# A change to a kernel

A Trainium2 kernel in Tile. Each change is traced through the code before it is run; then its result is given, and at the end why.

## The kernel

This version passes the check below. Parts that the changes do not touch are left out, as marked.

~~~python
from contextlib import ExitStack
import concourse.bass as bass
import concourse.tile as tile
from concourse import mybir
from concourse._compat import with_exitstack
F32 = mybir.dt.float32
I32 = mybir.dt.int32
AF = mybir.ActivationFunctionType
ALU = mybir.AluOpType
AX = mybir.AxisListType
P = 128
NEG = -9000000000000000.0
# ... lines 13 to 33 left out
):
    nc = tc.nc
    B, F, N = xT.shape
    NG, L = adj.shape[3], adj.shape[4]
    H, DH = 16, 32
    C = F // P
    HL = P // DH
    NT = N // P
    BM = B * NG
    S = 2 * NG
    W = H * S
    ND = NG - 1
    WD = H * 2 * ND
    R = P // HL
    HN = (N - NG) // 2
    SCALE = float(1.0 / DH**0.5)
    PSUM = bass.MemoryType.PSUM
    DRAM = bass.MemoryType.DRAM
    const = ctx.enter_context(tc.tile_pool(name="const", bufs=1))
    dram = ctx.enter_context(tc.tile_pool(name="dram", bufs=1, space=DRAM))
    late = ctx.enter_context(tc.tile_pool(name="late", bufs=1))
    load = ctx.enter_context(tc.tile_pool(name="load", bufs=2))
    sfp = ctx.enter_context(tc.tile_pool(name="sfp", bufs=3))
# ... lines 57 to 64 stand in the diff
    qw = const.tile([P, C, B], F32, name="qw")
    qwD = const.tile([P, 2, B], F32, name="qwD")
    wb_sb = const.tile([P, L], F32, name="wb_sb")
    bb_sb = const.tile([P, 1], F32, name="bb_sb")
    kvn = const.tile([P, C, BM], F32, name="kvn")
    near = [const.tile([P, C, WD], F32, tag=f"g{i}", name=f"g{i}") for i in range(2)]
    own = const.tile([P, HL - 1, 2], F32, name="own")
    cq_d = dram.tile([B, H, 2, NG], F32, name="cq_d")
    EARLY = 5
    parts_of = ((0, EARLY), (EARLY, B))
    vw_d = [dram.tile([2, C, (hi - lo) * NG, P], F32, name=f"vw_d{lo}") for lo, hi in parts_of]
    bd_d = [dram.tile([C, hi - lo, 32, HL + 1, DH], F32, name=f"bd_d{lo}") for lo, hi in parts_of]
    g_d = dram.tile([C * C, P, B - 2, WD // C], F32, name="g_d")
    nz_d = dram.tile([B, N], F32, name="nz_d")
    xs, xns, rss, adjs, nzs, sfs, cqs, gs, vds, ves = [{} for _ in range(10)]
    adds, fulls, wts, outs, held, conds, prods = {}, {}, {}, [], [None] * 3, {}, {}
    sums, parts, done = {}, {}, {}
    ksums, fsums, terms, weighs, smalls, cqD, nzD, outsum, outt, whole = [{} for _ in range(10)]
    def behind(one, other):
        if other is not None:
            info = mybir.DependencyInfo(mybir.DependencyClass.Sync, mybir.DependencyReason.DATA)
            tc.add_manual_dep(one.ins, other.ins.name, info, reason="loads in turn")
    def load_x(b, ks=range(C), ins=None):
        if ks[0] == 0:
            if b % 4 == 3:
                t = late.tile([P, B, HL, 2, ND], F32, tag="st", name=f"x{b}").rearrange("p b h d m -> p (b h d m)")
                xs[b] = t[:, : C * N].rearrange("p (c n) -> p c n", c=C)
            else:
                xs[b] = load.tile([P, C, N], F32, tag=f"x{b % 4}", name=f"x{b}", bufs=1)
        at = slice(ks[0], ks[-1] + 1)
        behind(nc.sync.dma_start(xs[b][:, at], xT[b].rearrange("(c p) n -> p c n", p=P)[:, at]), ins)
    def load_xn(b, h, ins=None, js=slice(0, 2)):
        if js.start == 0:
            xns[b, h] = load.tile([P, 2, F], F32, tag="xn", name=f"xn{b}_{h}")
        rows = xn[b].rearrange("(p h j) f -> p h j f", h=2, j=2)[:, h]
        behind(nc.sync.dma_start(xns[b, h][:, js], rows[:, js]), ins)
    def load_adj(b, h, ins=None, ts=slice(0, 2)):
        if ts.start == 0:
            adjs[b, h] = load.tile([P, 2, S * L], I32, tag="adj", name=f"adj{b}_{h}", bufs=3)
        a = adj[b, h * 2 * P : (h + 1) * 2 * P].rearrange("(t p) d m l -> p t (d m l)", p=P)
        behind(nc.sync.dma_start(adjs[b, h][:, ts], a[:, ts]), ins)
    def load_cq(b, ins=None):
        cqs[b] = load.tile([P, 2, HL, S], F32, tag="cq", name=f"cq{b}")
        for p in range(2):
            behind(nc.sync.dma_start(
                cqs[b][bass.ts(p, P // 2)].rearrange("p c h m -> p (c h m)"),
                cq_d[b : b + 1, bass.ts(p, H // 2)].rearrange("b h d m -> b (h d m)").partition_broadcast(P // 2),
            ), ins if p == 0 else None)
    def load_keys(b, ks=range(C), ins=None):
        if ks[0] == 0:
            gs[b] = const.tile([P, C, WD], F32, tag=f"g{b % 2}", name=f"g{b}", bufs=1)
        src = g_d[:, :, b - 2]
        at = slice(C * ks[0], C * (ks[-1] + 1))
        to = gs[b].rearrange("p c (a w) -> p (c a) w", a=C)[:, at]
        behind(nc.sync.dma_start(to, src.rearrange("x p w -> p x w")[:, at]), ins)
    def load_values(b, ins=None, home=None):
        pool, tag = home or (gp, "vd")
        vds[b] = pool.tile([P, 2, HL + 1, DH], F32, tag=tag, name=f"vd{b}", bufs=1)
        for a in range(HL):
            of = bd_d[b >= EARLY][a // 2 * 2 : a // 2 * 2 + 2, b if b < EARLY else b - EARLY]
            behind(nc.sync.dma_start(
                vds[b][bass.ts(a, R)].rearrange("p c j g -> p c (j g)"), of.rearrange("c r j g -> r c (j g)")
# ... lines 127 to 137 left out
    def apart(b, home=None):
        pool, tag = home or (gp, "ve")
        ves[b] = pool.tile([P, 2, HL - 1, 2, DH], F32, tag=tag, name=f"ve{b}", bufs=1)
        for c in range(2):
            nc.gpsimd.tensor_mul(
                ves[b][:, c], vds[b][:, c, 1:HL].unsqueeze(2).to_broadcast([P, HL - 1, 2, DH]),
                own.unsqueeze(3).to_broadcast([P, HL - 1, 2, DH]),
            )
    def blocks(n):
# ... lines 147 to 149 left out
        for e in range(HL):
            for i in range(2):
                j = (e * S) // 32 + i
                for d in range(2):
                    lo = max(e * S + d * NG, 32 * j)
                    hi = min(e * S + (d + 1) * NG, 32 * j + 32)
                    if lo < hi:
                        m, r = lo - e * S - d * NG, lo - 32 * j
                        found.append((bb[:, r : r + hi - lo, j], vv[d, :, m : m + hi - lo, e]))
        return found
    def spill(n, queue=nc.sync):
        for _ in range(n):
            queue.dma_start(*copies.pop(0))
# ... lines 163 to 170 left out
    def store_nz(b):
        nc.sync.dma_start(nz_d[b].rearrange("(p j) -> p j", j=4), rss.pop((b, "flag")))
    def load_nz(b, ins=None):
        nzs[b] = load.tile([P, N], F32, tag="nz", name=f"nz{b}")
        behind(nc.sync.dma_start(nzs[b], nz_d[b : b + 1].partition_broadcast(P)), ins)
    def row_sums(b):
        t = rss[b] = load.tile([P, 2, F], F32, tag="xn", name=f"rx{b}")[:, 0]
        nc.gpsimd.tensor_add(t, xs[b][:, 0], xs[b][:, 1])
# ... lines 179 to 185 stand in the diff
        nc.vector.tensor_scalar(nzs[b], ps[:, :N], 0.0, None, ALU.not_equal)
    def weight_sums():
        (a11, a12), (a21, a22) = [[ws_v[:, 2 * j : 2 * j + 2, bass.ts(i, F // 2)] for j in range(2)] for i in range(2)]
        s1, s2, s3, s4 = (ws_s[:, i] for i in range(4))
        nc.gpsimd.tensor_add(s1, a21, a22)
# ... lines 191 to 193 left out
    def half(l):
        return slice(NG + l * HN, NG + (l + 1) * HN)
    def x_block(b, j, l):
        return xs[b][:, 2 * j : 2 * j + 2, half(l)]
    def x_sum(b, n):
        if b > 0:
            t = xsum.tile([P, 2, HN], F32, tag=f"t{n}", name=f"t{b}_{n}")
        else:
            if n == 1:
                held[0] = sfp.tile([P, C, N], F32, tag="sf", name="t0")
            t = held[0][:, n - 1, : 2 * HN].rearrange("p (k n) -> p k n", k=2)
        sums[b, n] = t
        one, two = {
# ... lines 207 to 211 left out
        done["xsum"] = nc.gpsimd.tensor_sub(t, one, two)
    def product(b, n):
# ... lines 214 to 218 left out
            5: (0, lambda: sums[b, 1]),
            6: (1, lambda: sums[b, 2]),
            7: (2, lambda: sums[b, 3]),
        }[n]
        x = x()
# ... lines 224 to 230 stand in the diff
                    at = i * P + a * P // 2
                    if isinstance(w, tuple):
                        lhs = ws_v[:, 2 * w[1] + k, bass.ds(w[0] * F // 2 + at, P // 2)]
                    else:
                        lhs = ws_s[:, w, k, bass.ds(at, P // 2)]
                    to = parts[b, home][bass.ts(a, P // 2)]
                    nc.tensor.matmul(
                        to[:, bass.ts(i, HN)], lhs, x[:, k], start=first and i + k == 0,
                        stop=last and i + k == 2, skip_group_check=True,
                    )
                    if last and i + k == 2:
                        nc.tensor.matmul(
                            to[:, 2 * HN :], lhs, x[:, k, : 512 - 2 * HN], start=False, stop=True, skip_group_check=True
                        )
    def partial(b, f, l):
        to = block(b, f, l)
        for i in range(2):
            done["partial"] = nc.vector.scalar_tensor_tensor(
                to[:, i], nzs[b][:, half(l)], qw[:, 2 * f + i, b : b + 1], parts[b, "a"][:, bass.ts(i, HN)],
                ALU.mult, ALU.add,
            )
    def block(b, f, l):
        return sfs[b][:, 2 * f : 2 * f + 2, half(l)]
    def joined(b, key, f, l):
        done["joined"] = nc.vector.tensor_add(
            block(b, f, l), parts[b, key][:, : 2 * HN].rearrange("p (i n) -> p i n", i=2), block(b, f, l)
# ... lines 257 to 260 left out
    def mask_mul(b, h, labels=range(11)):
        a = adjs[b, h].rearrange("p t (m l) -> p (t m) l", l=L)
        if labels[0] == 0:
            prods[b, h] = (msk if h == 0 or b == 0 else xsum).tile(
                [P, 2 * S, L + 1], F32, tag="prod", name=f"prod{b}_{h}", bufs=1
# ... lines 266 to 273 left out
    def mask_count(b, h):
        a = adjs[b, h]
        cond = msk.tile([P, 2 * S], F32, tag="cond", name=f"cond{b}_{h}")
        done["count"] = nc.vector.tensor_reduce(cond, a.rearrange("p t (m l) -> p (t m) l", l=L), AX.X, ALU.add)
        nc.gpsimd.tensor_scalar(prods[b, h][:, :, L], cond, 0.0, NEG, ALU.is_le, ALU.mult)
    def mask_sum(b, h):
        add = conds[b, h] = msk.tile([P, 2 * S], F32, tag="add", name=f"add{b}_{h}")
        done["masks"] = nc.vector.tensor_reduce(add, prods.pop((b, h)), AX.X, ALU.add)
        adds[b, h] = msk.tile([P, HL, S], F32, tag=f"both{h}", name=f"both{b}_{h}")
    def mask_spread(b, h, quarters=range(4)):
        add = conds[b, h]
        for a in quarters:
            p, u = bass.ts(a // 2, P // 2), a % 2
            done["spread"] = nc.scalar.copy(
                adds[b, h][p].rearrange("p (t u) m -> p t u m", u=2)[:, :, u],
                add[bass.ts(u, P // 2)].rearrange("p (t m) -> p t m", t=2),
            )
# ... lines 291 to 294 left out
    def key_sum(b, n, engine=nc.gpsimd):
# ... lines 296 to 298 left out
        elif n < 3:
            ksums[b, n] = xsum.tile([P, 2, 2, WD // HL], F32, tag=f"k{n}", name=f"k{b}_{n}")
        to, one, two = {
# ... lines 302 to 306 left out
        done["ksum"] = engine.tensor_sub(to, one, two)
    def feat_sum(b, n, engine=nc.gpsimd):
        if n < 4:
            fsums[b, n] = xsum.tile([P, 2, N // 2], F32, tag=f"f{n}", name=f"f{b}_{n}")
# ... lines 311 to 313 left out
        to, one, two = {
# ... lines 315 to 318 left out
        done["fsum"] = engine.tensor_sub(to, one, two)
    def pair(name, n):
        return ps_s.tile([P, HL, N // 2], F32, tag=f"s{n % 2}", name=name, bufs=1)
    def wide(t):
        return t[:, :, : HL * S]
    def score_terms(slot, of, keys, ks, first=0, groups=range(4)):
        for g in groups:
            for k in ks:
                for p in range(2):
                    nc.tensor.matmul(
                        slot(g)[bass.ts(p, P // 2), : HL * S].rearrange("p (h m) -> p h m", m=NG)[:, :, 1:],
                        of(k)[:, bass.ds(first + g * P // 2, P // 2)],
                        keys(k, p).rearrange("p (h m) -> p h m", m=ND),
                        start=False, stop=k == ks[-1], skip_group_check=True,
                    )
    def score_product(b, n):
        of, keys, to = {
# ... lines 336 to 343 left out
        score_terms(lambda g: terms[b, to][:, g], lambda k: of[:, k], lambda k, q: keys[:, k, q], range(2))
# ... lines 345 to 348 left out
    def split(t):
        return t.rearrange("p g (h m) -> p g h m", m=S)
# ... lines 351 to 353 left out
    def seed_d(b):
        terms[b, "d"] = pair(f"ps_d{b}", b + 1)
        nc.scalar.activation(split(wide(terms[b, "d"])), by_node(b, 0), AF.Copy)
    def seed_c(b):
        terms[b, "c"] = accs.tile([P, HL, N // 2], F32, tag="c", name=f"ps_c{b}")
        nc.scalar.activation(wide(terms[b, "c"]), cqD[b].unsqueeze(1).to_broadcast([P, HL, HL * S]), AF.Copy)
    def full_block(b, c, l):
        t = (msk, xsum)[c].tile([P, 2 * S, L + 1], F32, tag="prod", name=f"full{b}_{c}{l}", bufs=1)
        t = whole[c, l] = t.rearrange("p m l -> p (m l)")[:, : HL * HL * S].rearrange("p (g w) -> p g w", g=HL)
        nc.gpsimd.tensor_add(split(t), cqs[b][:, c].unsqueeze(1).to_broadcast([P, HL, HL, S]), by_node(b, l))
    def seed_block(b, c, l, tiles):
        terms[c, l] = tiles
        n = HL // len(tiles)
        for i, t in enumerate(tiles):
# ... lines 368 to 374 left out
    def weigh_plain(b, c, l, i=0):
# ... lines 376 to 380 left out
        mx = soft.tile([P, n, per // HL], F32, tag="mx", name=f"mx{b}_{c}{l}{i}")
        nc.vector.tensor_reduce(mx, f, AX.X, ALU.max)
        at = weighs[b, c, l][:, bass.ts(i, n)]
# ... lines 384 to 387 left out
    def total_part(b, c, l, i):
        f = weighs[b, c, l][:, bass.ts(i, 2)].rearrange("p g (h m) -> p (g h) m", m=NG)
        sm = soft.tile([P, per // 2], F32, tag="sm", name=f"sm{b}_{c}{l}{i}")
        smalls[i] = terms[c, l][i][:, 0, bass.ds(HL * S, per // 2)] if i else sm
        nc.vector.tensor_reduce(sm, f, AX.X, ALU.add)
        nc.vector.reciprocal(smalls[i], sm)
    def normal_part(b, c, l, i, engine):
        f = weighs[b, c, l][:, bass.ts(i, 2)].rearrange("p g (h m) -> p (g h) m", m=NG)
        engine.tensor_mul(f, f, smalls.pop(i).unsqueeze(2).to_broadcast([P, per // 2, NG]))
# ... lines 397 to 400 left out
    def key_bias(b):
        cqD[b] = msk.tile([P, HL * S], F32, tag="cqD", name=f"cqD{b}", bufs=1)
        c0, c1 = (cqs[b][:, c].rearrange("p h m -> p (h m)") for c in range(2))
        nc.gpsimd.tensor_sub(cqD[b], c1, c0)
    def new_block(b, c, l):
        t = weighs[b, c, l] = soft.tile([P, HL, HL * S], F32, tag="w", name=f"w{b}_{c}{l}", bufs=4)
        return t
    def taken(b, c, l, ins=None):
        behind(nc.scalar.activation(new_block(b, c, l), wide(terms[b, "a"]), AF.Copy), ins)
    def masked(b, c, l):
        t = split(weighs[b, c, l])
        done["masked"] = nc.gpsimd.tensor_add(t, t, by_node(b, l))
    def lowered(b, c, l):
        done["lowered"] = nc.vector.tensor_add(
            split(new_block(b, c, l)), split(wide(terms[b, "a"])), by_node(b, l)
        )
    def joined_with(b, key, c, l):
        t = weighs[b, c, l]
        done["mixed"] = nc.vector.tensor_add(t, wide(terms[b, key]), t)
    def heads(t):
        return t.rearrange("p g (h m) -> p (g h) m", m=NG)
    per = HL * H // 2
    def weigh(b, c, l, engine=None):
        f = heads(weighs[b, c, l])
        if engine is None:
            mx = terms[b + (c < l), "d"][:, 2 * c + l, bass.ds(HL * S, per)]
        else:
            mx = soft.tile([P, per], F32, tag="mx", name=f"mx{b}_{c}{l}")
# ... lines 429 to 433 left out
    def total(b, c, l):
        sm = smalls[b, c, l] = soft.tile([P, per], F32, tag="sm", name=f"sm{b}_{c}{l}")
        nc.vector.tensor_reduce(sm, heads(weighs[b, c, l]), AX.X, ALU.add)
        done["sum"] = nc.vector.reciprocal(sm, sm)
    def normal(b, c, l):
        f = heads(weighs[b, c, l])
        done["normal"] = nc.gpsimd.tensor_mul(
            f, f, smalls.pop((b, c, l)).unsqueeze(2).to_broadcast([P, per, NG])
        )
    def turn(b, c, l):
        if b not in wts:
            wts[b] = work.tile([P, 2, 2, W], F32, tag="wt", name=f"wt{b}")
        done["turn"] = nc.vector.transpose(wts[b][:, c, l], weighs.pop((b, c, l)).rearrange("p g w -> p (g w)"))
    def new_outs(b, homes=None):
        homes = homes or ((accs, "f0"), (accs, "f1"), (accs, "c"))
        tiles = [
            pool.tile([P, 1 + (tag[0] != "f"), 512], F32, tag=tag, name=f"ps_o{b}_{tag}", bufs=1) for pool, tag in homes
# ... lines 451 to 457 left out
    def attend(b, spans=((0, 0, 2 * HL), (1, 0, 2 * HL)), banks=range(HL)):
        ve = ves[b].rearrange("p c j i g -> p c (j i g)")
        pairs, ones = ((1, 2, 1), (5, 2, 3)), ((0, 1, 0), (3, 1, 2), (4, 1, 2), (7, 1, 4))
        runs = (ones, spans[:1]), (pairs, spans), (ones, spans[1:])
        for c, lo, hi, at, n, j in [(*span, *of) for group, those in runs for span in those for of in group]:
            for a in banks:
                r = bass.ts(a, R)
                nc.tensor.matmul(
                    outsum[b][a][bass.ds(at // 2 * DH, n * DH), bass.ds(c * N // 2 + lo * R, (hi - lo) * R)].rearrange(
                        "p (n r) -> p n r", r=R
                    ),
                    ve[r, c, bass.ds((at - 1) * DH, n * DH)] if 0 < j < HL else vds[b][r, c, j],
                    wts[b][r, c].rearrange("p l (g w) -> p (l g) w", g=HL)[:, lo:hi, bass.ts(j, 32)],
                    start=False, stop=n == 1 + (c == 0), skip_group_check=True,
# ... lines 472 to 474 left out
    def finish(b, a):
        if b not in outt:
            outt[b] = work.tile([P, C, N], F32, tag="o", name=f"o{b}", bufs=1)
# ... lines 478 to 481 left out
    def relieve(b, a):
        if b not in outt:
            outt[b] = work.tile([P, C, N], F32, tag="o", name=f"o{b}", bufs=1)
        to = spread_out(outt[b], a)
        nc.scalar.activation(to, outsum[b][a].rearrange("p (c n r) -> p c n r", c=2, r=R), AF.Relu)
    def residual(b, a):
        to = spread_out(outt[b], a)
        nc.gpsimd.tensor_add(to, to, spread_out(xs[b], a))
    def end(b, p, c, engine, us=slice(0, 2)):
        to, of = (
            t[:, 2 * p + c].rearrange("p (n u r) -> p u n r", u=2, r=R)[:, us] for t in (outt[b], xs[b])
        )
        ps = ends[b][p][:, us, bass.ts(c, N // 2)].rearrange("p u (n r) -> p u n r", r=R)
        if engine is nc.vector:
            for u in range(us.stop - us.start):
                nc.vector.scalar_tensor_tensor(to[:, u], ps[:, u], 0.0, of[:, u], ALU.max, ALU.add)
        elif engine is nc.scalar:
            nc.scalar.activation(to, ps, AF.Relu)
        else:
            engine.tensor_add(to, to, of)
    def add_rows(b, p, c, engine):
        to = outt[b][:, 2 * p + c]
        engine.tensor_add(to, to, xs[b][:, 2 * p + c])
    def store(b, cs, ins=None):
        for c in cs:
            behind(nc.sync.dma_start(out[b, bass.ts(c, P)], outt[b][:, c]), ins)
    def feed_a(b):
        t, _ = parts[b] = [accs.tile([P, 512], F32, tag=f"f{i}", name=f"ps_f{b}_{i}") for i in range(2)]
        for i in range(2):
            nc.scalar.activation(t[:, bass.ts(i, HN)], nzs[b][:, half(0)], AF.Copy, scale=qw[:, 2 + i, b : b + 1])
    def feed_d(b):
        for i in range(2):
            nc.scalar.activation(
                parts[b][1][:, bass.ts(i, HN)], nzs[b][:, half(0)], AF.Copy, scale=qwD[:, i, b : b + 1]
            )
    def flag_difference(b):
        nzD[b] = xsum.tile([P, HN], F32, tag="nzD", name=f"nzD{b}")
        nc.gpsimd.tensor_sub(nzD[b], nzs[b][:, half(1)], nzs[b][:, half(0)])
    def feed_c(b):
        for i in range(2):
            nc.scalar.activation(parts[b][1][:, bass.ts(i, HN)], nzD[b], AF.Copy, scale=qw[:, 2 + i, b : b + 1])
    def feed(b, j):
        return parts[b][j][:, : 2 * HN].rearrange("p (i n) -> p i n", i=2)
    def self_product(b, n):
# ... lines 526 to 535 left out
        for i in range(2):
            for k in range(2):
                for a in range(2):
                    at = i * P + a * P // 2
                    if isinstance(w, tuple):
                        lhs = ws_v[:, 2 * w[1] + k, bass.ds(w[0] * F // 2 + at, P // 2)]
                    else:
                        lhs = ws_s[:, w, k, bass.ds(at, P // 2)]
                    nc.tensor.matmul(
                        parts[b][n in (2, 3, 5)][bass.ts(a, P // 2), bass.ts(i, HN)], lhs, x[:, k],
                        start=False, stop=k == 1, skip_group_check=True,
                    )
    def self_sum(b, n):
        if n < 4:
            sums[b, n] = xsum.tile([P, 2, HN], F32, tag=f"t{n}", name=f"t{b}_{n}")
        to, one, two = {
# ... lines 552 to 556 left out
        done["xsum"] = nc.gpsimd.tensor_sub(to, one, two)
    def self_copy(b, f, l):
        done["copied"] = nc.scalar.activation(block(b, f, l), feed(b, 0), AF.Copy)
    def self_join(b, f, l):
        done["joined"] = nc.vector.tensor_add(block(b, f, l), feed(b, 1), block(b, f, l))
    def self_lift(b):
        for i in range(2):
            done["lift"] = nc.vector.scalar_tensor_tensor(
# ... lines 565 to 571 stand in the diff
        kvT = sp.tile([P, C, BM], F32, name="kvT")
        q_sb = sp.tile([P, C, B], F32, name="q_sb")
        sel = sp.tile([P, B], F32, name="sel")
        bs_sb = sp.tile([P, C], F32, name="bs_sb")
        bk_sb = sp.tile([P, 2, C], F32, name="bk_sb")
        bq_sb = sp.tile([P, 2, C], F32, name="bq_sb")
        bqw = sp.tile([P, 2, C], F32, name="bqw")
        bqbd = sp.tile([P, 2, C, DH], F32, name="bqbd")
        ones = sp.tile([P, P], F32, name="ones")
        br_sb = sp.tile([P, F], F32, name="br_sb")
        ws_q = load.tile([P, C, F], F32, tag="x2", name="ws_q", bufs=1)
        wk_sb = [sfp.tile([P, C, F], F32, tag="sf", name=f"wk{d}") for d in range(2)]
        kvD = sfp.tile([P, C, N], F32, tag="sf", name="kvD")[:, :, : B * ND]
        with tc.tile_pool(name="setup_k", bufs=1) as sk:
# ... lines 586 to 589 left out
            ps_q = ps_s.tile([P, 2, 512], F32, tag="s0", name="ps_q4", bufs=1)
            for a in range(HL):
                nc.vector.memset(ps_q[:, 0, bass.ts(a, F // HL)], 0.0)
            for c in range(C):
                nc.vector.memset(bqbd[:, :, c], 0.0)
            nc.gpsimd.memset(sel, 0.0)
            for k in range(C):
                nc.gpsimd.affine_select(
# ... lines 598 to 604 stand in the diff
                queue.dma_start(sb, src.rearrange("(c p) f -> p c f", p=P))
            def kv_rows(k):
                rows(xkv[:, k : k + 1], xkvT[bass.ts(k, P)])
            def weight_rows(k, queue):
                rows(ws_v[:, k : k + 1], wsT[bass.ts(k, P)], queue)
            for k in range(C - 1):
# ... lines 611 to 622 left out
            for d in range(2):
                rows(wq_sb[:, d], wq[d])
            nc.sync.dma_start(br_sb, b_row.partition_broadcast(P))
            load_x(0)
            nc.sync.dma_start(wb_sb, w_bias.partition_broadcast(P))
            load_adj(0, 0)
            nc.sync.dma_start(bq_sb, bq)
            nc.sync.dma_start(bb_sb, b_bias.partition_broadcast(P))
# ... lines 631 to 642 stand in the diff
                        kv_ps[fc][bass.ts(a, w), :BM], ws_v[:, k, bass.ds(fc * P + a * w, w)], xkv[:, k],
                        start=(k == 0), stop=(k == C - 1),
                    )
            for k in range(C - 1):
                for fc in range(C - (k == C - 2)):
                    kv_terms(fc, k, 2 * R)
            for k in range(C):
                nc.tensor.matmul(
                    ps_q[bass.ds(k * DH, B), 0], q_sb[:, k], ws_q[:, k], start=True, stop=True
                )
            ps_n = ps_s.tile([P, 2, 512], F32, tag="s1", name="ps_nk", bufs=1)[:, 0]
# ... lines 654 to 659 left out
            for c in range(C):
                for a in range(HL):
                    nc.tensor.matmul(
                        ps_q[bass.ts(a, R), 1, bass.ts(c, B)], q4[:, bass.ds(c * P + a * R, R)], sel, start=True, stop=True
                    )
            ps_w = ps_q[:, 1, : C * B].rearrange("p (c b) -> p c b", b=B)
            nc.scalar.copy(qw, ps_w)
            for fc, k in ((1, 3), (2, 3), (3, 2), (3, 3)):
                kv_terms(fc, k)
            for fc in range(C):
                qp = sk.tile([P, B, NG], F32, tag="qp", name=f"qp{fc}", bufs=4)
                engine = nc.gpsimd if fc else nc.vector
                engine.tensor_mul(
                    qp, nzk.rearrange("p (b m) -> p b m", m=NG),
                    (qw if fc else ps_w)[:, fc].unsqueeze(2).to_broadcast([P, B, NG]),
                )
                nc.vector.tensor_add(
                    kvn[:, fc], kv_ps[fc][:, :BM], qp.rearrange("p b m -> p (b m)")
# ... lines 678 to 684 stand in the diff
            nc.vector.tensor_sub(qwD, qw[:, :2], qw[:, 2:])
            weight_sums()
            row_sums(0)
# ... lines 688 to 694 stand in the diff
                        nc.tensor.matmul(
                            ps[bass.ts(a, R), : B * ND], wk_sb[d][:, k, bass.ds(jc * P + a * R, R)], kvD[:, k],
                            start=(k == 0), stop=(k == C - 1),
                        )
                if len(ks) == C:
                    key_end(d, jc)
            def key_end(d, jc):
                by = bk_sb[:, d, jc : jc + 1]
                nc.vector.tensor_scalar(khD[:, d * C + jc], of[d, jc][:, : B * ND], by, by, ALU.add, ALU.subtract)
            early = ps_s.tile([P, 2, 512], F32, tag="s0", name="ps_k", bufs=1)
            of = {(d, 0): early[:, d] for d in range(2)}
            def bias_terms(d, c):
                t = msk.tile([P, H * S], F32, tag="full", name=f"bqt{d}{c}")[:, :F]
                nc.vector.scalar_tensor_tensor(
                    t, wq_sb[:, d, c], 1.0, br_sb, ALU.mult, ALU.mult, accum_out=bqw[:, d, c : c + 1],
                )
            def biases():
                nc.vector.tensor_add(bqw, bqw, bq_sb)
                for hl in range(HL):
                    nc.scalar.activation(
                        bqbd[bass.ts(hl, DH), :, :, hl], bqw[bass.ts(hl, DH)], AF.Copy, scale=SCALE
# ... lines 716 to 722 stand in the diff
                        start=True, stop=True,
                    )
# ... lines 725 to 731 stand in the diff
                    nc.gpsimd.dma_start(
                        cq_d[:, bass.ts(c, HL), d].rearrange("b h m -> h b m"),
                        t[c * DH : c * DH + HL].rearrange("p (b m) -> p b m", m=NG),
                    )
            ended = []
# ... lines 737 to 743 stand in the diff
                        nc.tensor.matmul(
                            ps[bass.ds(i * rows + a * R, R)], kvT[:, k, bass.ds(t * P + a * R, R)], wo_sb[d][:, k],
                            start=(k == 0), stop=(k == C - 1),
                        )
                if k == C - 1:
                    ended.append((t, ds, ps))
            def value_pieces():
                while ended:
                    t, ds, ps = ended.pop()
                    rows = min(P, BM - t * P)
                    if (t, ds) == (1, (1,)):
                        v = load.tile([P, 2, S * L], F32, tag="adj", name="v11", bufs=3).rearrange("p t w -> p (t w)")[:, :F]
                    else:
                        v = msk.tile([P, H * S], F32, tag="full", name=f"v{t}{ds[0]}")[:, :F]
                    nc.vector.scalar_tensor_tensor(v, br_sb, 0.5, ps, ALU.mult, ALU.add)
                    for i, d in enumerate(ds):
                        edge = EARLY * NG
                        for n, lo, hi in ((0, 0, edge), (1, edge, rows)) if t == 0 else ((1, 0, rows),):
                            nc.gpsimd.dma_start(
                                vw_d[n][d, :, bass.ds(t * P + lo - n * edge, hi - lo)].rearrange("c r w -> r c w"),
                                v[bass.ds(i * rows + lo, hi - lo)].rearrange("p (c w) -> p c w", c=C),
# ... lines 765 to 804 stand in the diff
                            )
                        nc.sync.dma_start(g_d[C * fc + hg], st[:, 2:].rearrange("p b h d m -> p b (h d m)"))
            def block_product(n):
                product(0, n)
                f, args = {
# ... lines 810 to 813 left out
                f(*args)
            steps = {
                "b": [(biases, ())],
                "c": [(bias_scores, (d,)) for d in range(2)],
                "m": [(bias_terms, (d, c)) for c in range(C) for d in range(2)],
                "n": [(row_flags, (b,)) for b in range(2)],
                "p": [(block_product, (n,)) for n in (1, 2, 6, 7, 5, 4, 3)],
# ... lines 821 to 840 stand in the diff
                        key_rows(*rest[r], (k,))
                if C - 1 in ks:
# ... lines 843 to 905 stand in the diff
                    load_cq(1)
    accs = ctx.enter_context(tc.tile_pool(name="ps_loop", bufs=1, space=PSUM))
    soft = ctx.enter_context(tc.tile_pool(name="soft", bufs=2))
    gp = ctx.enter_context(tc.tile_pool(name="gp", bufs=1))
    xsum = ctx.enter_context(tc.tile_pool(name="xsum", bufs=1))
    work = ctx.enter_context(tc.tile_pool(name="work", bufs=2))
    with tc.manual_schedule():
# ... lines 913 to 916 left out
        for b in range(B - 1):
            one, two, more, further = b > 0, b > 1, b + 1 < B, b + 2 < B
            def at(yes, f, *args):
                if yes:
                    f(*args)
            score_product(b, 1)
            key_sum(b, 2)
            at(one, weigh, b - 1, 0, 1)
# ... lines 925 to 927 left out
            elif more:
# ... lines 929 to 940 left out
            if more:
# ... lines 942 to 944 left out
            if more:
                feed_d(b + 1)
                self_sum(b + 1, 2)
            at(one, key_bias, b)
            at(more, flag_difference, b + 1)
            score_product(b, 2)
            at(one, expo, b - 1, 0, 1)
# ... lines 952 to 960 left out
            if more:
                at(one, mask_mul, b + 1, 0, range(0, 4))
# ... lines 963 to 967 left out
            if more:
                at(one, load_keys, b + 1, range(1, 2), done["weigh"])
# ... lines 970 to 973 left out
                at(one, mask_mul, b + 1, 0, range(4, 7))
            at(b == 1, self_join, b + 1, 0, 0)
            if one:
# ... lines 977 to 981 left out
            if more:
# ... lines 983 to 986 left out
                mask_mul(b + 1, 0, range(7 if one else 0, 11))
            if b != 1:
                total(b, 0, 0)
                at(one and more, load_keys, b + 1, range(2, 3), done["sum"])
# ... lines 991 to 999 left out
            at(one and more, load_keys, b + 1, range(3, 4), done["sum" if b == 1 else "lowered"])
            at(two, turn, b - 1, 0, 1)
            at(two and more, load_cq, b + 1, done.get("turn"))
            at(two, apart, b - 1)
            if more:
                self_product(b + 1, 6)
                self_lift(b + 1)
                at(further, load_x, b + 2, range(1), done["lift"])
                mask_count(b + 1, 0)
            if b == 1:
                turn(0, 0, 1)
                load_cq(2, done["turn"])
            at(further, load_x, b + 2, range(1, 2), done["count"])
            turn(b, 0, 0)
            at(further, load_x, b + 2, range(2, 3), done["turn"])
# ... lines 1015 to 1021 left out
            if more:
                mask_sum(b + 1, 0)
                at(further, load_x, b + 2, range(3, 4), done["masks"])
# ... lines 1025 to 1031 left out
            at(0 < b < B - 3, load_xn, b + 3, 0, done["mixed"], slice(0, 1))
            at(0 < b and further, store_nz, b + 2)
            weigh(b, 1, 1)
            at(0 < b < B - 3, load_xn, b + 3, 0, done["weigh"], slice(1, 2))
            if more:
# ... lines 1037 to 1044 left out
            at(more, mask_mul, b + 1, 1, range(6, 11))
# ... lines 1046 to 1049 left out
            if more:
                at(b == 1, apart, 0)
                at(b != 1 and further, key_sum, b + 1, 1)
                mask_spread(b + 1, 0)
                mask_count(b + 1, 1)
                at(0 < b < B - 3, load_xn, b + 3, 1, done["count"], slice(0, 1))
                self_join(b + 1, 1, 1)
                at(0 < b < B - 3, load_xn, b + 3, 1, done["joined"], slice(1, 2))
# ... lines 1058 to 1066 left out
            at(further, load_adj, b + 2, 0, done["mixed"], slice(0, 1 + (b == 0)))
            weigh(b, 1, 0)
            at(one, new_outs, b - 1)
            at(one, seed_out, b - 1, 2)
            at(one, seed_out, b - 1, 3)
            expo(b, 1, 0)
            def rounds(b):
                turn(b, 1, 1)
                at(further, load_adj, b + 2, 0, done["turn"], slice(1, 2))
                if one:
                    if more:
# ... lines 1078 to 1142 left out
        load_values(b, home=(xsum, "k1"))
# ... lines 1144 to 1209 left out
def kernel(**inputs):
# ... lines 1211 to 1217 left out
    B, N, F = x.shape
    NG = 20
# ... lines 1220 to 1240 left out
    arrays, args = {}, []
    for name, a in host.items():
        a = np.ascontiguousarray(a)
        arrays[f"in_{name}"] = a
        args.append(nc.dram_tensor(f"in_{name}", a.shape, mybir.dt.from_np(a.dtype), kind="ExternalInput").ap())
    args.append(nc.dram_tensor("out_T", (B, F, N), F32, kind="ExternalOutput").ap())
# ... lines 1247 to 1250 left out
~~~

## The check

Each version is built for the chip and then run in the instruction-level simulator with its race detector on. The run must end, and the outputs must be finite and agree with the reference within bounds. A version can fail by a data race, a semaphore race, a deadlock, NaN or inf, wrong values, a read of memory that it has not written, or a refusal by the build. The simulator fills memory that was never written with NaN and refuses most reads of bytes that still belong to an earlier tile. Tile gives a tile its slot at its first write; tiles of one tag take their slots in the order in which the code first writes them, while other ready work may be reordered; a deadlock over slots is found when the kernel is built.

## Change 1, to the kernel above

~~~diff
--- before.py
+++ after.py
@@ -57,8 +57,8 @@
     msk = ctx.enter_context(tc.tile_pool(name="msk", bufs=2))
     ps_s = ctx.enter_context(tc.tile_pool(name="ps_s", bufs=2, space=PSUM))
     acc = {}
-    def bank(name):
-        return acc["pool"].tile([P, 512], F32, tag="acc", name=name)
+    def bank(name, i):
+        return acc["pool"].tile([P, 512], F32, tag=f"acc{i}", name=name)
     ctx.enter_context(tc.manual_schedule())
     ws_v = const.tile([P, C, F], F32, name="ws_v")
     ws_s = const.tile([P, 4, 2, F // 2], F32, name="ws_s")
@@ -179,7 +179,7 @@
         for k in range(2, C):
             nc.gpsimd.tensor_add(t, t, xs[b][:, k])
     def row_flags(b):
-        ps = bank(f"ps_nz{b}")
+        ps = bank(f"ps_nz{b}", 1)
         for a in range(HL):
             nc.tensor.matmul(ps[bass.ts(a, R), :N], ones[:, :R], rss[b], start=True, stop=True)
         nzs[b] = load.tile([P, N], F32, tag="nz", name=f"nz{b}")
@@ -224,7 +224,7 @@
         home = "d" if n == 2 else "c" if n in (3, 5) else "a"
         first, last = n in (1, 2, 5), n in (2, 3, 4)
         if first:
-            parts[b, home] = bank(f"ps_{home}{b}")
+            parts[b, home] = bank(f"ps_{home}{b}", int(home == "a"))
         for i in range(2):
             for k in range(2):
                 for a in range(2):
@@ -565,7 +565,7 @@
                 block(b, 0, 1)[:, i], nzs[b][:, half(1)], qwD[:, i, b : b + 1],
                 parts[b][0][:, bass.ts(i, HN)], ALU.mult, ALU.add,
             )
-    with tc.tile_pool(name="setup", bufs=1) as sp, tc.tile_pool(name="ps_acc", bufs=4, space=PSUM) as acc["pool"]:
+    with tc.tile_pool(name="setup", bufs=1) as sp, tc.tile_pool(name="ps_acc", bufs=1, space=PSUM) as acc["pool"]:
         wq_sb = sp.tile([P, 2, C, F], F32, name="wq_sb")
         wo_sb = [sp.tile([P, C, F], F32, name="wo0")]
         khD = sp.tile([P, 2 * C, B * ND], F32, name="khD")
@@ -598,7 +598,8 @@
                     out=sel, in_=sel, pattern=[[-1, B]], compare_op=ALU.not_equal, fill=1.0,
                     base=-k * DH, channel_multiplier=1,
                 )
-            warm = bank("ps_warm")
+            extra = acc["pool"].tile([P, 2, 512], F32, tag="t2", name="ps_kv")
+            warm = extra[:, 1]
             for _ in range(6):
                 nc.tensor.matmul(warm[:, :P], ones, ones, start=True, stop=True)
             def rows(sb, src, queue=nc.sync):
@@ -631,12 +632,10 @@
             wo_sb.append(load.tile([P, C, F], F32, tag="x2", name="wo1", bufs=1))
             for d in range(2):
                 rows(wo_sb[d], woT[d])
-            load_x(1)
-            load_adj(0, 1)
             nc.gpsimd.tensor_add(rsk, xkv[:, 0], xkv[:, 1])
             for k in range(2, C):
                 nc.gpsimd.tensor_add(rsk, rsk, xkv[:, k])
-            kv_ps = [bank(f"ps_kv{fc}") for fc in range(C)]
+            kv_ps = [*(bank(f"ps_kv{fc}", fc) for fc in range(2)), extra[:, 0], extra[:, 1]]
             def kv_terms(fc, k, w=R):
                 for a in range(P // w):
                     nc.tensor.matmul(
@@ -678,7 +677,7 @@
                 )
                 each = kvn[:, fc].rearrange("p (b m) -> p b m", m=NG)
                 nc.vector.tensor_sub(
-                    kvD[:, fc].rearrange("p (b m) -> p b m", m=ND), each[:, :, 1:],
+                    kvD[:, fc].rearrange("p (m b) -> p b m", b=B), each[:, :, 1:],
                     each[:, :, :1].to_broadcast([P, B, ND]),
                 )
                 nc.scalar.activation(kvT[:, fc], kvn[:, fc], AF.Identity, bias=bs_sb[:, fc : fc + 1])
@@ -688,7 +687,7 @@
             own_rows()
             def key_rows(d, jc, ks=range(C)):
                 if ks[0] == 0 and (d, jc) not in of:
-                    of[d, jc] = bank(f"ps_k{d}{jc}")
+                    of[d, jc] = bank(f"ps_k{d}{jc}", d)
                 ps = of[d, jc]
                 for k in ks:
                     for a in range(HL):
@@ -716,7 +715,7 @@
                     )
         with tc.tile_pool(name="setup_g", bufs=3) as sg:
             def bias_scores(d):
-                ps = bank(f"ps_c{d}")
+                ps = bank(f"ps_c{d}", 1)
                 for c in range(C):
                     nc.tensor.matmul(
                         ps[bass.ts(c, DH), : B * ND], bqbd[:, d, c], khD[:, d * C + c],
@@ -725,7 +724,7 @@
                 t = stages["c"][:, d, :BM]
                 nc.scalar.copy(
                     t.rearrange("p (b m) -> p b m", m=NG)[:, :, 1:],
-                    ps[:, : B * ND].rearrange("p (b m) -> p b m", m=ND),
+                    ps[:, : B * ND].rearrange("p (m b) -> p b m", b=B),
                 )
                 nc.gpsimd.tensor_add(t, t, bb_sb.to_broadcast([P, BM]))
                 for c in range(C):
@@ -737,7 +736,7 @@
             def values(t, ds, k):
                 rows = min(P, BM - t * P)
                 if k == 0:
-                    held[1 + t // 2] = bank(f"ps_v{t}{ds[0]}")
+                    held[1 + t // 2] = bank(f"ps_v{t}{ds[0]}", int((t, ds) == (0, (1,))))
                 ps = held[1 + t // 2]
                 for i, d in enumerate(ds):
                     for a in range(rows // R):
@@ -765,40 +764,39 @@
                             )
             stages = {"c": load.tile([P, 2, F], F32, tag="xn", name="c")}
             nc.gpsimd.memset(stages["c"][:, :, :BM], 0.0)
-            def keys(runs):
-                pairs = [ps_s.tile([P, 2, 512], F32, tag=f"s{i}", name=f"ps_g{runs[0]}{i}", bufs=1) for i in range(2)]
-                at = 0
-                for fc, hg, d, lo, hi in runs:
-                    n = (hi - lo) * ND
-                    for hl in range(HL):
-                        r = bass.ts(hl, DH)
-                        nc.tensor.matmul(
-                            pairs[hl // 2][:, hl % 2, at : at + n], wq_sb[r, d, hg, bass.ts(fc, P)],
-                            khD[r, d * C + hg, lo * ND : hi * ND], start=at == 0, stop=True, skip_group_check=True,
-                        )
-                    at += n
-                if not units and runs is bursts[-1]:
-                    for hl in range(HL):
-                        r = bass.ts(hl, DH)
-                        nc.tensor.matmul(
-                            pairs[hl // 2][:, hl % 2, at:], wq_sb[r, 0, 0, :P], khD[r, 0, : 512 - at],
-                            start=False, stop=True, skip_group_check=True,
-                        )
-                at = 0
-                for fc, hg, d, lo, hi in runs:
-                    n = (hi - lo) * ND
+            def keys(n):
+                runs = bursts[n]
+                pairs = [ps_s.tile([P, 2, 512], F32, tag=f"s{i}", name=f"ps_g{n}{i}", bufs=1) for i in range(2)]
+                both = acc["pool"].tile([P, 2, 512], F32, tag="t2", name=f"ps_g{n}2") if n + 1 < len(bursts) else None
+                each = [sorted(runs, key=lambda run: hl % 2 == (run[5] > 0)) for hl in range(HL)]
+                gone = [0] * HL
+                while any(each):
+                    hl = min((hl for hl in range(HL) if each[hl]), key=lambda hl: gone[hl])
+                    fc, hg, d, lo, hi, more, at = each[hl].pop(0)
+                    r, w = bass.ts(hl, DH), (hi - lo) * B
+                    gone[hl] += w
+                    to = both[:, hl // 2, bass.ds(hl % 2 * 256 + at, w)] if more else pairs[hl // 2][:, hl % 2, bass.ds(at, w)]
+                    if more and hl % 2 and at == 0:
+                        behind(nc.tensor.nop(), done["key", hl - 1])
+                    one = nc.tensor.matmul(
+                        to, wq_sb[r, d, hg, bass.ts(fc, P)], khD[r, d * C + hg, lo * B : hi * B],
+                        start=at == 0 and not (more and hl % 2), stop=True, skip_group_check=True,
+                    )
+                    if more:
+                        done["key", hl] = one
+                for fc, hg, d, lo, hi, more, at in runs:
                     if (fc, hg) not in stages:
                         stages[fc, hg] = (late if hg == C - 1 else sg).tile([P, B, HL, 2, ND], F32, tag="st", name=f"st{fc}{hg}")
                     st = stages[fc, hg]
                     for half in range(2):
-                        to = st[:, lo:hi, bass.ts(half, 2), d].rearrange("p b h m -> p h b m")
-                        of = pairs[half][:, :, at : at + n].rearrange("p h (b m) -> p h b m", m=ND)
+                        to = st[:, :, bass.ts(half, 2), d, lo:hi].rearrange("p b h m -> p h m b")
+                        of = both[:, half].rearrange("p (h w) -> p h w", h=2) if more else pairs[half]
+                        of = of[:, :, bass.ds(at, (hi - lo) * B)].rearrange("p h (m b) -> p h m b", b=B)
                         if half == 0:
                             nc.scalar.activation(to, of, AF.Copy, scale=SCALE)
                         else:
                             nc.vector.tensor_scalar(to, of, SCALE, None, ALU.mult)
-                    at += n
-                    if d == 1 and hi == B:
+                    if d == 1 and hi == ND:
                         for b in range(2):
                             nc.gpsimd.tensor_copy(
                                 near[b][:, fc, bass.ts(hg, WD // C)], st[:, b].rearrange("p h d m -> p (h d m)")
@@ -821,20 +819,18 @@
                 "v": [(values, (t, (d,), k)) for t in range(2) for d in range(2) for k in range(C)],
                 "w": [(values, (2, (0, 1), k)) for k in range(C)],
             }
-            plan = "mmvv bvv vvc vvc vvn vvw vw vw wn p p p p p p p".split()
-            units = [(fc, hg, d, b) for fc in range(C) for hg in range(C) for d in range(2) for b in range(B)]
+            plan = "mm mmm mmmvvv vvv vvvb cvvv vvc vvn wwwn wp pp pp pp".split()
+            units = [(fc, hg, d, m) for fc in range(C) for hg in range(C) for d in range(2) for m in range(ND)]
             bursts = []
-            while units:
-                runs = []
-                for fc, hg, d, b in units[: 25 + (len(bursts) % 5 < 3)]:
-                    if runs and runs[-1][:3] == (fc, hg, d):
-                        runs[-1] = (*runs[-1][:4], b + 1)
+            for lo in range(0, len(units), 48):
+                bursts.append([])
+                for i, (fc, hg, d, m) in enumerate(units[lo : lo + 48]):
+                    more, at = i // 32, i % 32 * B
+                    if at and tuple(bursts[-1][-1][:3]) == (fc, hg, d):
+                        bursts[-1][-1][4] = m + 1
                     else:
-                        runs.append((fc, hg, d, b, b + 1))
-                del units[: 25 + (len(bursts) % 5 < 3)]
-                bursts.append(runs)
+                        bursts[-1].append([fc, hg, d, m, m + 1, more, at])
             rest = [(d, hg) for hg in range(C) for d in range(2)]
-            first = None
             for rs, ks in (((0, 2), (0, 1)), ((1, 3), (0, 1)), ((0, 1), (2, 3)), ((2, 3), (2, 3))):
                 for k in ks:
                     for r in rs:
@@ -843,63 +839,57 @@
                     for r in rs:
                         key_end(*rest[r])
             del rest[:4]
-            for n, runs in enumerate(bursts):
-                for i in range(len(rest)):
-                    if (i < 1 and n > 0) or any(fc == 0 and (d, hg) == rest[0] for fc, hg, d, _, _ in runs):
-                        key_rows(*rest.pop(0))
-                if n in (3, 4):
-                    values(*steps["v"].pop(0)[1])
+            for n in range(len(bursts)):
                 if n == 0:
                     bo_rows = [load.tile([P, N], F32, tag="nz", name=f"bo{d}") for d in range(2)]
                     for d in range(2):
                         nc.sync.dma_start(bo_rows[d], bout[d : d + 1].partition_broadcast(P))
-                keys(runs)
-                if n == 8:
+                keys(n)
+                if n == 1:
+                    load_x(1)
+                if n == 2:
+                    load_adj(0, 1)
+                if n == 5:
                     mask_count(0, 0)
-                if n == 14:
+                if n == 9:
                     mask_count(0, 1)
-                if n == 17:
+                if n == 11:
                     mask_sum(0, 1)
-                value_pieces()
-                if rest:
-                    for kind in "mm" if n else ():
-                        f, args = steps[kind].pop(0)
-                        f(*args)
-                    continue
-                if n == 7:
+                if n < 2:
+                    for _ in range(2):
+                        key_rows(*rest.pop(0))
+                if n == 4:
                     mask_mul(0, 0)
-                first = n if first is None else first
-                for kind in plan[n - first] if n - first < len(plan) else ():
+                for kind in plan[n]:
                     f, args = steps[kind].pop(0)
                     f(*args)
                     if kind == "w":
                         value_pieces()
-                if n == first:
+                value_pieces()
+                if n == 2:
                     for d in range(2):
                         nc.gpsimd.tensor_add(br_sb, br_sb, bo_rows[d])
-                if n > first:
-                    value_pieces()
-                if n == 10:
-                    mask_sum(0, 0)
-                    load_cq(0)
-                if n == 9:
+                if n == 5:
                     row_sums(1)
                     copies = blocks(0)
-                if n > 13:
+                if n == 6:
+                    mask_sum(0, 0)
+                if 5 < n < 12:
                     spill(1, nc.gpsimd)
                     spill(1)
-                if n == 11:
+                if n == 7:
+                    load_cq(0)
                     mask_mul(0, 1)
                     new_self(0)
                     for i in range(1, 5):
                         x_sum(0, i)
-                if 10 < n < 15:
-                    mask_spread(0, 0, (n - 11,))
-                if n == 16:
+                if 6 < n < 9:
+                    mask_spread(0, 0, (2 * n - 14, 2 * n - 13))
+                if n == 10:
                     gs.update(enumerate(near))
                     key_sum(0, 1)
                     load_adj(1, 0)
-                if n == 18:
+                if n == 11:
                     mask_spread(0, 1)
                     key_bias(0)
                     load_adj(1, 1)
~~~

### Trace

1. Hunks in order.
- `bank(name, i)`: tags `acc0`/`acc1` replace `acc`.
- `row_flags`: bank `acc1`.
- `product`: home "a" on `acc1`, "d" and "c" on `acc0`.
- `ps_acc` pool: bufs 4 to 1.
- `extra`, tag `t2`, two banks; `warm = extra[:, 1]`.
- `load_x(1)` and `load_adj(0, 1)` leave the early setup.
- `kv_ps`: acc0, acc1, both banks of `extra`.
- `kvD` columns become (m b).
- `key_rows`: tag by `d`.
- `bias_scores`: `acc1`; read as (m b).
- `values`: `acc1` only for (0,(1,)).
- `keys(n)`: rewritten, new tile `both` on `t2`, a `nop`, new start flags; the padding matmuls go.
- `plan`, `units`, `bursts`: 48 units per burst.
- Burst loop: calls re-timed.

2. Sizes. H=16, NG=20, ND=19, HL=4, R=32. `WD // C` holds HL·2·ND = 152 of WD = 608, so C=4. `at = i % 32 * B` in a 256-column half gives B ≤ 8, and 32·8 = 256, so B=8 and BM=160. PSUM: s0 and s1 take 4 banks, acc0 + acc1 + t2 take 4. The total is 8, as before.

3. Bursts. Units: 4·4·2·19 = 608 = 12·48 + 32, so 13 bursts; `plan` has 13 words. The last has 32 units, all `more` = 0, and `both` is None only there. Plan counts: m 8, v 3+3+3+3+2+2 = 16, w 4, p 7, c 2, n 2, b 1, each equal to its list. Both `more` levels restart `at` at 0, so each carries at most 256 columns; `more` = 1 carries 16·8 = 128.

4. Burst 0 by hand: runs (0,0,0,0..19,at 0), (0,0,1,0..13,at 152), then more=1 (0,0,1,13..19,at 0), (0,1,0,0..10,at 48). It needs khD for rest[0..2], done beforehand. Burst 1 (units 48–95) reaches hg=2 at unit 76, d=1 at 95; `key_rows` for rest[4], rest[5] follow `keys(0)`. Burst 2 (96–143) reaches hg=3 at 114 and 133; those rows follow `keys(1)`. Every khD read has its writer ahead.

5. Order inside `keys`. The sort key puts more=0 first for even hl, more=1 first for odd hl. Burst 0 then opens with hl 0 more=0 (gone 152), then hl 1 with more=1, at=0. That executes `behind(nc.tensor.nop(), done["key", hl - 1])`. The key ("key", 0) is set only under `if more:`, and hl 0 has issued no such matmul yet. This points to a KeyError at trace, so the sort needs rechecking.

6. Recheck of the key `hl % 2 == (run[5] > 0)`. For hl=0: more=0 gives 0 == False = True, more=1 gives False. False sorts first, so even hl take more=1 first. For hl=1: more=1 gives True and sorts last. Step 5 had it reversed. True order in burst 0: hl0 more (48), hl1 plain (152), hl2 more (48), hl3 plain (152), hl0 more (128), hl2 more (128), hl0 plain (280), hl2 plain (280), hl1 plain (256), hl3 plain (256), then hl1 more at=0 with its nop. `done["key", 0]` is then hl0's last `more` matmul of this burst. In general, odd hl reaches `more` at gone=256, when even hl has gone ≥ 256 > 128. The key always exists and names the last one.

7. Start flags in `both`. Bank `hl // 2`: the even hl starts at column 0 and clears the bank's bits; its later runs and the odd hl's columns 256+ use `start=False` on cleared bits and overwrite. The Trainium skill, "PSUM — Partial Sum Buffer", gives this idiom for disjoint columns. All outputs cover 128 partitions and values come out right. Readers take only written columns.

8. Row tiles in one bank. hl0 (rows 0–31) and hl1 (rows 32–63) both write `both[:, 0]`; likewise hl2 and hl3 write `both[:, 1]`. The same skill page says different row tiles may not access one bank at once and software must synchronise them. Does the nop do so? `behind` adds a Sync edge from the nop to hl0's last `more` matmul, so the nop waits on that matmul's completion increment. The page warns that an increment on a trailing nop signals nothing; here the nop waits instead, and the sequencer issues the hl1 matmul after it under `manual_schedule`. Later hl1 runs follow in program order. Across bursts `both` is a new tile and waits for the release of `t2`. The edge is attached to the nop, not to the matmul; by queue order it closes.

9. Readers of `both`: ScalarE reads bank 0, VectorE bank 1. Two engines, different banks, and Tile orders each read against the PE writes of that bank.

10. Removed padding. The old last burst filled `pairs` up to column 512, which suggests later reads of unwritten columns in s0/s1. Now columns 256–511 are written earlier by `ps_q` ([:, 0] fully) and partly by others; the new `keys` never writes them. Loop tiles are [P, HL, N//2] and read `wide` parts and `mx` at offset HL·S = 160 after writing them. The reason for the padding could be written-bits: loop matmuls use `start=False` onto ScalarE seeds and need bits set. The `pair` tile puts groups 1 and 3 at columns 256–415 of each bank (N//2 = 256, since `nz` tiles hold `bout` rows of F=512).

11. Follow that. Each burst's `start=at == 0` clears all bits of each pairs bank. The last burst then sets columns 0–255 only; columns 256–511 stay clear. `seed_d` does `terms[b, "d"] = pair(f"ps_d{b}", b + 1)` and writes the mask by `nc.scalar.activation`. `score_terms` then adds with `start=False` into `slot(g)`. For g=1 and g=3 the bits are clear, so the first matmul overwrites the seed rather than adding to it. Old code: the padding under `if not units and runs is bursts[-1]` set bits from `at` to 512. Does anything after the last `keys` set them? `plan[12]` runs products on acc banks only; the padding in `product` serves those banks. Lines 913–916 are left out. In the printed lines nothing restores the bits.

12. Effect. For b=0, `ps_d0` on s1 loses the `by_node(b, 0)` mask, with NEG terms, in groups 1 and 3 for columns m ≥ 1. After that first write the bits are set, so later batches are right. Batch 0's softmax loses masking for half of those nodes: finite, different weights.

13. Slots. acc0: values (0,0) is written in bursts 2–3; `vvv` in burst 3 ends it at the first v and opens (0,1) on acc1. Burst 4 ends (0,1), then opens (1,0) on acc0, released by `value_pieces` after burst 3. Burst 5: `c` on acc1 is free. Burst 6 `vvc` ends (1,0) and opens (1,1) on acc0 while (1,0) is unread until `value_pieces` at the burst's end. Count: v1–3, v4–6, v7–9, v10–12, v13–14, v15–16; (1,0) is v9–12 and ends in burst 5, so that clash does not arise. Burst 4's v9 follows (0,0)'s read. Products: a on acc1, d then c on acc0, each joined before the next.

14. Remaining: `br_sb` is completed at n=2 before the first `value_pieces` with work (n=3), after all `m`. `load_cq(0)` at n=7 follows `c` at 5 and 6. `spill` takes 12 copies.

15. Weighing. The row-tile sharing is closed by the nop and is at most possible. The cleared bits in columns 256–511 of s0/s1 hold on every schedule and the simulator follows them. The forecast is finite wrong values in batch 0.

Verdict before the run: it gives wrong values (chance of passing: 22 in 100).

### Result

The version passed the check.

## Why change 1 passed

A near version failed with a data race:

~~~text
PsumBankConflict: PSUM bank conflict (core 0): PE WRITE(ps_g02_375) and the earlier PE WRITE(ps_g02_375) both use PSUM bank 4, partitions 0-31, and nothing orders them: the earlier instruction is PE instruction #197 and engine PE is only synchronized with PE instructions through #132. PSUM collision: two Tensor Engine matmuls from different row tiles (stationary operands at SBUF partitions 0 and 32, tiling mode 32x128) write the same PSUM bank quadrant (partitions 0-127 and 0-127) without ordering. The PE array runs different row tiles of one tiling mode concurrently; on trn2 this is NRT error 1004 (PSUM_COLLISION) at 4 or more fp32 columns per matmul and silently wrong sums at 1-2 columns.
[cut]
~~~

From that version to this one:

~~~diff
--- before.py
+++ after.py
@@ -777,8 +777,12 @@
                     gone[hl] += w
                     to = both[:, hl // 2, bass.ds(hl % 2 * 256 + at, w)] if more else pairs[hl // 2][:, hl % 2, bass.ds(at, w)]
-                    nc.tensor.matmul(
+                    if more and hl % 2 and at == 0:
+                        behind(nc.tensor.nop(), done["key", hl - 1])
+                    one = nc.tensor.matmul(
                         to, wq_sb[r, d, hg, bass.ts(fc, P)], khD[r, d * C + hg, lo * B : hi * B],
                         start=at == 0 and not (more and hl % 2), stop=True, skip_group_check=True,
                     )
+                    if more:
+                        done["key", hl] = one
                 for fc, hg, d, lo, hi, more, at in runs:
                     if (fc, hg) not in stages:
@@ -823,5 +827,5 @@
                 for i, (fc, hg, d, m) in enumerate(units[lo : lo + 48]):
                     more, at = i // 32, i % 32 * B
-                    if at and bursts[-1][-1][:3] == (fc, hg, d):
+                    if at and tuple(bursts[-1][-1][:3]) == (fc, hg, d):
                         bursts[-1][-1][4] = m + 1
                     else:
~~~

The riskiest place is the new tile `both`. Heads `hl` 0 and 1 (stationary rows at partitions 0 and 32) both write `both[:, 0]`, one bank. The Trainium skill, "PSUM — Partial Sum Buffer", states that different row tiles may not access one bank at once and that software must synchronise them; the message agrees. The original kernel gave each `hl` its own bank through `pairs[hl // 2][:, hl % 2]`.

The near version lacked the guard and failed on `ps_g02`, which is `both` of burst 0: two PE writes, tiles 0 and 32, bank 4, unordered. The other changed line, `tuple(bursts[-1][-1][:3])`, only lets units merge into runs, since a list slice never equals a tuple; it orders nothing. The guard is `behind(nc.tensor.nop(), done["key", hl - 1])`. It waits on the even head's last `more` matmul, which the sort issues first. That a wait on a nop holds the next matmul was not run on a chip.

Removing the padding is safe because B is 16. The step `values(2, (0, 1), k)` stacks two blocks of `BM - 2 * P` rows, a multiple of 32, in 128 partitions, and BM is 20·B, so BM = 320. The last burst has 608 − 12·48 = 32 units, 32·16 = 512 columns per `pairs` bank. Every written-bit is set again, so the loop's `start=False` matmuls add to their seeds.

The trace in hindsight. Step 2 went wrong: "in a 256-column half gives B ≤ 8, and 32·8 = 256, so B=8". It assumed that 32 units fill a half of `both`. The slice `units[lo : lo + 48]` leaves only 16 `more` units, and 16·16 = 256. With BM = 160, `rows = min(P, BM - t * P)` is negative for t = 2. The old loop's `n == 18` also needs at least 19 bursts, and B = 8 gives 10.

Step 11's "sets columns 0–255 only" is therefore false, as is step 10's "the new `keys` never writes them"; step 12 and the forecast of step 15 fall with them. Step 10's guess that the padding served the written-bits fits the code. The passing version has no overwritten seed.

The column counts of steps 3, 4 and 6 double. Plain runs total 512 columns and `more` runs 256; burst 0 has widths 304, 208, 96 and 160. The issue order in step 6 stands. Step 8 found the real guard.

To carry over. When a change drops padding matmuls that kept PSUM written-bits set, fix the unprinted size from two independent places in the code before counting the columns that the last `start=True` group covers. When two row tiles of one tiling mode come to share a bank quadrant, find the wait or an explicit drain between their matmuls.
